# A change to a kernel

A Trainium2 kernel in raw Bass for eight cores. Each change is traced through the code before it is run; then its result is given, and at the end why.

## The inputs

From the reference program:

~~~python
kernel_name = 'mk_seq_preln_d1_jaxref_1024_db268a'
def setup_inputs(seed: int = 0):
    np.random.seed(seed)
    _w = jnp.asarray
    def _L0_attn_setup():
        import jax, jax.numpy as jnp
        import numpy as np
        NUM_HEADS = 1
        LN_EPS = 1e-05
        key = jax.random.key(seed)
        ks = jax.random.split(key, 4)
        B, L, D = (8, 4096, 1024)
        x = jax.random.normal(ks[0], (B, L, D), dtype=jnp.float32)
        qkv_w = jax.random.normal(ks[1], (3 * D, D), dtype=jnp.float32) * np.float32(np.sqrt(1.0 / D))
        qkv_b = jnp.zeros((3 * D,), dtype=jnp.float32)
        proj_w = jax.random.normal(ks[2], (D, D), dtype=jnp.float32) * np.float32(np.sqrt(1.0 / D))
        proj_b = jnp.zeros((D,), dtype=jnp.float32)
        return {'x': x, 'norm_w': jnp.ones((D,), dtype=jnp.float32), 'norm_b': jnp.zeros((D,), dtype=jnp.float32), 'qkv_w': qkv_w, 'qkv_b': qkv_b, 'proj_w': proj_w, 'proj_b': proj_b}
    _L0_attn_in = _L0_attn_setup()
    def _L0_ffn_setup():
        import jax, jax.numpy as jnp
        import numpy as np
        MANT_BITS = 8
        _PWL_X = jnp.linspace(-4.0, 4.0, 33, dtype=jnp.float32)
        _PWL_Y = 0.5 * _PWL_X * (1.0 + jax.lax.erf(_PWL_X / jnp.sqrt(jnp.float32(2.0))))
        def float2fix(x, mantissa_bits):
            s = jnp.float32(2.0 ** mantissa_bits)
            q = jnp.round(x * s) / s
            return x + jax.lax.stop_gradient(q - x)
        def pwlin_gelu_basic(x, mantissa_bits_in, mantissa_bits_out):
            xq = float2fix(x, mantissa_bits_in)
            y = jnp.interp(xq, _PWL_X, _PWL_Y)
            y = jnp.where(xq > 4.0, xq, jnp.where(xq < -4.0, jnp.float32(0.0), y))
            return float2fix(y, mantissa_bits_out)
        key = jax.random.key(seed)
        k_x, k_w1, k_b1, k_w2, k_b2 = jax.random.split(key, 5)
        dim, ff_dim = (1024, 4096)
        B, S = (32, 512)
        sc1 = 1.0 / np.sqrt(dim)
        sc2 = 1.0 / np.sqrt(ff_dim)
        return {'x': jax.random.normal(k_x, (B, S, dim), dtype=jnp.float32), 'w1': jax.random.uniform(k_w1, (dim, ff_dim), jnp.float32, -sc1, sc1), 'b1': jax.random.uniform(k_b1, (ff_dim,), jnp.float32, -sc1, sc1), 'w2': jax.random.uniform(k_w2, (ff_dim, dim), jnp.float32, -sc2, sc2), 'b2': jax.random.uniform(k_b2, (dim,), jnp.float32, -sc2, sc2)}
    _L0_ffn_in = _L0_ffn_setup()
    _d = {
        "L0_attn_x": _L0_attn_in["x"],
        "L0_attn_norm_w": _L0_attn_in["norm_w"],
        "L0_attn_norm_b": _L0_attn_in["norm_b"],
        "L0_attn_qkv_w": _L0_attn_in["qkv_w"],
        "L0_attn_qkv_b": _L0_attn_in["qkv_b"],
        "L0_attn_proj_w": _L0_attn_in["proj_w"],
        "L0_attn_proj_b": _L0_attn_in["proj_b"],
        "L0_ffn_w1": _L0_ffn_in["w1"],
        "L0_ffn_b1": _L0_ffn_in["b1"],
        "L0_ffn_w2": _L0_ffn_in["w2"],
        "L0_ffn_b2": _L0_ffn_in["b2"],
    }
    _x0 = _d["L0_attn_x"]
    _d["L0_attn_x"] = jax.random.normal(jax.random.fold_in(jax.random.key(seed), 1), (16, 2048, 1024), dtype=_x0.dtype)
    del _x0
    return _d
~~~

## The kernel

This version passes the check below. Parts that the changes do not touch are left out, as marked.

~~~python
import contextlib
import numpy as np
import ml_dtypes
import concourse.bass as bass
import concourse.mybir as mybir
from concourse.bass_utils import run_bass_kernel_spmd
F32 = mybir.dt.float32
BF16 = mybir.dt.bfloat16
I32 = mybir.dt.int32
AF = mybir.ActivationFunctionType
ALU = mybir.AluOpType
AX = mybir.AxisListType
T = 4096
TB = 2048
NB = 16
D = 1024
FF = 4096
NF = 32
LAG = 5
SCALE = float(np.float32(1.0) / np.float32(np.sqrt(np.float32(2048.0))))
EPS = 1e-5
BASE = 1152
CAP = 229344
OFF_Z = BASE
OFF_WQ = OFF_Z + 32768
OFF_WK = OFF_WQ + 16384
OFF_P = OFF_WK + 16384
OFF_GW = OFF_P + 16384
OFF_WV = OFF_GW + 16384
OFF_TM = OFF_WV + 16384
OFF_ZT = OFF_TM + 16384
OFF_N = OFF_ZT + 32768
OFF_EZ = OFF_N + 16384
OFF_RING = OFF_EZ + 4096
OFF_RB = OFF_RING + 6 * 4096
OFF_NW = OFF_RB + 4096
OFF_ROWS = OFF_NW + 4096
OFF_BVR = OFF_ROWS + 4096
OFF_SMALL = OFF_BVR + 2048
DTB = {F32: 4, BF16: 2, I32: 4}
LO = [0, 1, 2, 3]
HI = [4, 5, 6, 7]
XB = [LO, HI]
YB = [HI, LO]
G_GROUPS = [(0, 512, 1024, 0, 0), (1, 640, 1024, 1, 0), (7, 896, 1024, 1, 384), (2, 768, 1024, 2, 0),
            (6, 768, 1024, 2, 256), (3, 896, 1024, 3, 0), (5, 640, 1024, 3, 128), (3, 384, 896, 4, 0),
            (2, 256, 768, 5, 0), (4, 512, 1024, 6, 0), (1, 128, 640, 7, 0), (0, 0, 512, 8, 0)]
G_BANK = [[0, 1, 2, 3, 7, 6, 0, 5, 4], [2, 3, 1, 2, 3, 0, 1, 2, 3]]
G_SLOTS = [[0], [1, 2], [3, 4], [5, 6], [7], [8], [9], [10], [11]]
OUT0_SLOTS = {0: [0, 1], 1: [2], 2: [3], 3: [4], 4: [5], 6: [6], 7: [7], 8: [8]}
TR_PLACE = {7: (1, 0), 6: (2, 0), 5: (3, 0), 4: (0, 0), 3: (0, 512), 2: (3, 640), 1: (2, 768)}
def h_bank(n):
    return 4 + (n % 4 if n < 32 else n % 2)
def build_program():
    nc = bass.Bass("TRN2", target_bir_lowering=False, dynamic_dma_scratch_size=1024)
    def din(name, shape, dtype=F32):
        return nc.dram_tensor(name, shape, dtype, kind="ExternalInput").ap()
# ... lines 58 to 60 left out
    wv_h = din("wv_h", [8, 128, 1024])
    p_h = din("p_h", [8, 128, 1024])
    w1_h = din("w1_h", [32, 128, 1024])
    w2_h = din("w2_h", [32, 128, 1024])
# ... lines 65 to 73 left out
    ys = nc.dram_tensor("ys", [T, D], F32, kind="ExternalOutput").ap()
    zscr = nc.dram_tensor("zscr", [T, D], BF16, kind="Internal").ap()
    z2scr = nc.dram_tensor("z2scr", [T, D], BF16, kind="Internal").ap()
    x1scr = nc.dram_tensor("x1scr", [T, D], F32, kind="Internal").ap()
    with contextlib.ExitStack() as stack:
        E = stack.enter_context
        def sb(name, shape, dtype, off):
            need = DTB[dtype]
            for s_ in shape[1:]:
                need *= s_
            assert off + need <= CAP, (name, off, need)
            return nc.alloc_sbuf_tensor_at(name, list(shape), dtype, offset=off)
        Z = sb("Z", [128, 16, 1024], BF16, OFF_Z)
        wq = sb("wq", [128, 8, 1024], BF16, OFF_WQ)
        wk = sb("wk", [128, 8, 1024], BF16, OFF_WK)
        pw = sb("pw", [128, 8, 1024], BF16, OFF_P)
        gm = sb("gm", [128, 8, 1024], BF16, OFF_GW)
        wsm = sb("wsm", [128, 8, 1024], BF16, OFF_GW)
# ... lines 92 to 125 left out
        def small(name, shape, dtype=F32):
            need = DTB[dtype]
            for s_ in shape[1:]:
                need *= s_
            off = small_next[0]
            small_next[0] = off + (need + 31) // 32 * 32
            return sb(name, shape, dtype, off)
# ... lines 133 to 150 left out
        mx = small("mx", [128, 16])
        mxb = small("mxb", [128, 16])
        su = small("su", [128, 16])
        rc = small("rc", [128, 16])
        sc = small("sc", [128, 8])
        colq = small("colq", [128, 8, 2], BF16)
        colk = small("colk", [128, 8, 2], BF16)
        bvn = small("bvn", [128, 8])
        bvs = small("bvs", [128, 8])
        ceps = small("ceps", [128, 1])
        ceps2 = small("ceps2", [128, 1])
        c025 = small("c025", [128, 1])
        ones = small("ones", [128, 1])
        warm = small("warm", [128, 1])
        pf = E(nc.psum_tensor("pf", [128, 4096], F32))
        def bank(i, n=512, off=0):
            return pf[:, 512 * i + off:512 * i + off + n]
        def bank16(i):
            return pf[:, 512 * i:512 * (i + 1)].bitcast(BF16)
        names = ["d_const", "d_nwb", "d_nbb", "d_rows", "d_pb", "d_b2", "d_zst", "d_zt",
                 "pe_g", "pe_tr", "pe_t1", "pe_sum", "pe_mv", "pe_s", "pe_m", "pe_n", "pe_rb", "pe_out",
                 "pe_h", "pe_y", "pe_o",
                 "v_set", "v_bn", "v_st", "v_sr", "v_nms", "v_ap", "v_a12", "v_g", "v_t1", "v_sc", "v_col", "v_rows",
                 "v_max", "v_mb", "v_bv", "v_bvs", "v_bvr", "v_rc", "v_w", "v_m", "v_n", "v_rb",
                 "v_x1", "v_bn2", "v_st2", "v_sr2", "v_bits", "v_ar", "v_mul", "v_h", "v_u", "v_o",
                 "a_sd", "a_z", "a_wk", "a_sdx", "a_tr", "a_t1", "a_exp", "a_m", "a_n", "a_tl", "a_sd2",
                 "a_z2", "a_k", "a_g", "a_i",
                 "g_acc", "g_nms2", "g_wq", "g_p", "g_wv", "g_rb", "g_w1", "g_w2", "g_d", "g_b2"]
        S = {n: E(nc.semaphore(n)) for n in names}
        d_ring = [E(nc.semaphore(f"d_ring{i}")) for i in range(6)]
        d_x1st = [E(nc.semaphore(f"d_x1st{i}")) for i in range(4)]
        d_z2st = [E(nc.semaphore(f"d_z2st{i}")) for i in range(2)]
        d_z2cm = [E(nc.semaphore(f"d_z2cm{i}")) for i in range(2)]
        d_xh = [E(nc.semaphore(f"d_xh{i}")) for i in range(6)]
        d_out = [E(nc.semaphore(f"d_out{i}")) for i in range(6)]
        d_xin = [E(nc.semaphore(f"d_xin{i}")) for i in range(16)]
        d_wkin = [E(nc.semaphore(f"d_wkin{i}")) for i in range(8)]
        d_w2 = [E(nc.semaphore(f"d_w2{i}")) for i in range(4)]
        U_WQ, U_WV, U_P, U_X1 = 0, 8, 16, 24
        U_O = [40, 104]
        U_W1, U_W2A = 56, 88
        def landed(eng, u):
            eng.wait_ge(d_ring[u % 6], 16 * (u // 6 + 1))
        def sync_program(s):
            def wait_slot(u):
                p = u - 6
                if p < U_WV:
                    s.wait_ge(S["g_wq"], p - U_WQ + 1)
                elif p < U_P:
                    s.wait_ge(S["g_wv"], p - U_WV + 1)
                    s.wait_ge(S["v_bv"], p - U_WV + 1)
                elif p < U_X1:
                    s.wait_ge(S["g_p"], p - U_P + 1)
                elif p < U_O[0]:
                    s.wait_ge(S["a_z"], 16 + p - U_X1 + 1)
                elif p < U_W1:
                    s.wait_ge(S["a_tl"], p - U_O[0] + 1)
                elif p < U_W2A:
                    s.wait_ge(S["g_w1"], p - U_W1 + 1)
                elif p < U_O[1]:
                    s.wait_ge(S["g_w2"], p - U_W2A + 1)
                else:
                    s.wait_ge(S["a_tl"], 16 + p - U_O[1] + 1)
            def load(u, src):
                if u >= 6:
                    wait_slot(u)
                s.dma_start(out=ring[u % 6][:], in_=src).then_inc(d_ring[u % 6], 16)
            def store_z(t):
                s.dma_start(out=zscr[128 * t:128 * (t + 1), :], in_=Z[:, t % 16, :]).then_inc(S["d_zst"], 16)
            def load_zt(b, js):
                for j in js:
                    s.dma_start(out=zt[:, j, :], in_=zscr[TB * b:TB * (b + 1), 128 * j:128 * (j + 1)],
                                transpose=True).then_inc(S["d_zt"], 16)
            def load_z2cm(c):
                for j in range(8):
                    s.dma_start(out=z2cm[c % 2][:, j, :],
                                in_=z2scr[512 * c:512 * (c + 1), 128 * j:128 * (j + 1)],
                                transpose=True).then_inc(d_z2cm[c % 2], 16)
            def x_tile(g):
                return xs[128 * g:128 * (g + 1), :]
            for t in range(16):
                s.dma_start(out=xin[t][:], in_=x_tile(t)).then_inc(d_xin[t], 16)
            for j in range(6):
                load(U_WQ + j, wq_h[j])
            s.dma_start(out=nwb[:], in_=nwb_h).then_inc(S["d_nwb"], 16)
            for dst, src in ((ident[:], ident_h), (cols[:], cols_h), (c2[:], c2_h)):
                s.dma_start(out=dst, in_=src).then_inc(S["d_const"], 16)
            for j in range(6, 8):
                load(U_WQ + j, wq_h[j])
            for j in range(8):
                s.wait_ge(S["a_z"], j + 1)
                s.dma_start(out=wkin[j][:], in_=wk_h[j]).then_inc(d_wkin[j], 16)
            s.dma_start(out=nbb[:], in_=nbb_h).then_inc(S["d_nbb"], 16)
            for j in range(6):
                load(U_WV + j, wv_h[j])
            s.dma_start(out=bq2[:], in_=bq2_h).then_inc(S["d_rows"], 16)
            s.dma_start(out=bk2[:], in_=bk2_h).then_inc(S["d_rows"], 16)
            for t in range(16):
                s.wait_ge(S["a_z"], t + 1)
                store_z(t)
            for j in range(6, 8):
                load(U_WV + j, wv_h[j])
            s.dma_start(out=rbb[:], in_=pbb_h).then_inc(S["d_pb"], 16)
            for j in range(8):
                load(U_P + j, p_h[j])
            s.wait_ge(S["a_wk"], 8)
            s.wait_ge(S["d_zst"], 256)
            load_zt(0, range(2))
            for t in range(6):
                load(U_X1 + t, x_tile(16 + t))
            load_zt(0, range(2, 8))
            for t in range(16):
                s.wait_ge(S["a_z"], 16 + t + 1)
                store_z(16 + t)
                if t < 10:
                    load(U_X1 + t + 6, x_tile(16 + t + 6))
                else:
                    load(U_O[0] + t - 10, x_tile(t - 10))
            def store_z2(g):
                s.wait_ge(S["a_z2"], g + 1)
                s.dma_start(out=z2scr[128 * g:128 * (g + 1), :], in_=z2b[g % 2][:]).then_inc(d_z2st[g % 2], 16)
            def out_stores(b):
                for m in range(16):
                    g = 16 * b + m
                    if m < 10:
                        load(U_O[b] + m + 6, x_tile(g + 6))
                    s.wait_ge(S["v_x1"], g + 1)
                    s.dma_start(out=x1scr[128 * g:128 * (g + 1), :], in_=xo[g % 4][:]).then_inc(d_x1st[g % 4], 16)
                    if m >= 1:
                        store_z2(g - 1)
                store_z2(16 * b + 15)
            out_stores(0)
            for k in range(6):
                load(U_W1 + k, w1_h[k])
            s.wait_ge(S["pe_out"], 16)
            s.wait_ge(S["d_zst"], 512)
            s.dma_start(out=bq2[:], in_=bq2_h).then_inc(S["d_rows"], 16)
            s.dma_start(out=bk2[:], in_=bk2_h).then_inc(S["d_rows"], 16)
            s.wait_ge(S["g_rb"], 16)
            s.wait_ge(S["v_x1"], 16)
            s.dma_start(out=rbb[:], in_=pbb_h).then_inc(S["d_pb"], 16)
            load_zt(1, range(8))
            for k in range(6, 32):
                load(U_W1 + k, w1_h[k])
            s.wait_ge(S["pe_s"], 16)
            s.wait_ge(S["v_g"], 24)
# ... lines 297 to 299 left out
            for k in range(16):
                load(U_W2A + k, w2_h[k])
            for m in range(6):
                load(U_O[1] + m, x_tile(16 + m))
            out_stores(1)
            s.wait_ge(S["g_rb"], 32)
            s.dma_start(out=b2b[:], in_=b2b_h).then_inc(S["d_b2"], 16)
            s.wait_ge(S["a_tl"], 32)
# ... lines 308 to 311 left out
            def half_tile(ap, c, k):
                r = 128 * (4 * c + k % 4)
                return ap[r:r + 128, 512 * (k // 4):512 * (k // 4 + 1)]
            def load_half(n):
                if n >= 6:
                    s.wait_ge(d_out[n % 6], 16 * (n // 6))
                s.dma_start(out=xh[n % 6][:], in_=half_tile(x1scr, n // 8, n % 8)).then_inc(d_xh[n % 6], 16)
# ... lines 319 to 321 left out
            for n in range(64):
                c, k = n // 8, n % 8
                if k == 0 and c < 6:
                    s.wait_ge(S["pe_h"], 32 * (c + 1))
                    load_z2cm(c + 2)
# ... lines 327 to 332 left out
        def tensor_program(t):
            def g_mm(b, idx, tile, start, stop):
                row, c0, c1, gb_, off = G_GROUPS[idx]
                first = off == 0
                return t.matmul(bank(G_BANK[b][gb_], c1 - c0, off), Z[:, tile, 128 * row:128 * (row + 1)],
                                Z[:, tile, c0:c1], start=start, stop=stop, skip_group_check=not first)
            def transposes(b, j):
                if j == 7 or b == 1:
                    t.wait_ge(S["d_const"], 48)
                bk, off = TR_PLACE[j]
                out = bank16(bk)
                for i in range(j):
                    mm = t.transpose(out[:, off + 128 * i:off + 128 * (i + 1)], gm[:, i, 128 * j:128 * (j + 1)],
                                     ident[:])
                mm.then_inc(S["pe_tr"], 1)
            def col_sums(b, bk):
                t.wait_ge(S["g_acc"], 15 * (b + 1))
                for j in range(8):
                    mm = t.matmul(bank(bk, 1, j), acc[:, 128 * j:128 * (j + 1)], ones[:], start=True, stop=True)
                mm.then_inc(S["pe_sum"], 1)
            def t1_tile(b, i):
                h, d = i // 8, 7 - i % 8 if b == 0 else i % 8
                if b == 0 and h == 0 and d < 7:
                    t.wait_ge(S["a_tr"], 7 - d)
                if i >= 4:
                    q = i - 4
                    t.wait_ge(S["v_t1"] if q % 2 else S["a_t1"], 8 * b + q // 2 + 1)
                for j in range(8):
                    if b == 0 and h == 0 and d == 7:
                        t.wait_ge(S["g_wq"], j + 1)
                    mm = t.matmul(bank(YB[b][3 - i % 4]), gm[:, j, 128 * d:128 * (d + 1)],
                                  wq[:, j, 512 * h:512 * (h + 1)], start=(j == 0), stop=(j == 7))
                mm.then_inc(S["pe_t1"], 1)
            def matvecs(b):
# ... lines 367 to 372 left out
                for h in range(2):
                    for j in range(8):
                        if b == 0 and h == 0:
                            t.wait_ge(S["a_wk"], j + 1)
                        mm = t.matmul(pf[0:2, 512 * XB[b][2 + h]:512 * XB[b][2 + h] + 512], colk[:, j, :],
                                      wk[:, j, 512 * h:512 * (h + 1)], start=(j == 0), stop=(j == 7))
                    mm.then_inc(S["pe_mv"], 1)
            def scores(b):
                t.wait_ge(S["a_t1"], 8 * (b + 1))
                t.wait_ge(S["v_t1"], 8 * (b + 1))
                for qt in range(8):
                    pair = YB[b][2 * (qt % 2)]
                    if qt >= 2:
                        t.wait_ge(S["a_exp"], 8 * b + qt - 1)
                    for d in range(8):
                        for h in range(2):
                            t.matmul(bank(pair + h), t1m[:, d, 128 * qt:128 * (qt + 1)],
                                     wk[:, d, 512 * h:512 * (h + 1)], start=(d == 0), stop=False)
                    if qt == 0:
                        t.wait_ge(S["v_rows"], 4 * (b + 1))
                    for h in range(2):
                        mm = t.matmul(bank(pair + h), rq[0:2, 128 * qt:128 * (qt + 1)],
                                      rk[0:2, 512 * h:512 * (h + 1)], start=False, stop=True)
                    mm.then_inc(S["pe_s"], 1)
            def wait_m(b, i):
                t.wait_ge(S["v_m"] if i % 2 else S["a_m"], 8 * b + i // 2 + 1)
            def m_stage(b):
                for qt in range(8):
                    t.wait_ge(S["v_w"], 8 * b + qt + 1)
                    if b == 0:
                        t.wait_ge(S["g_p"], qt + 1)
                    for i in range(4):
                        mm = t.matmul(bank(XB[b][i]), wsm[:, qt, 128 * (i // 2):128 * (i // 2 + 1)],
                                      pw[:, qt, 512 * (i % 2):512 * (i % 2 + 1)], start=(qt == 0), stop=(qt == 7))
                        if qt == 7:
                            mm.then_inc(S["pe_m"], 1)
                for i in range(4, 16):
                    if i >= 8:
                        wait_m(b, i - 8)
                    kt, h = i // 2, i % 2
                    bk = (XB[b] + YB[b])[i % 8]
                    for qt in range(8):
                        mm = t.matmul(bank(bk), wsm[:, qt, 128 * kt:128 * (kt + 1)],
                                      pw[:, qt, 512 * h:512 * (h + 1)], start=(qt == 0), stop=(qt == 7))
                    mm.then_inc(S["pe_m"], 1)
            def wait_n_slot(b, s):
                if s in (8, 9):
                    t.wait_ge(S["v_rb"], 2 * b + s - 7)
                else:
                    j = s if s < 8 else s - 2
                    t.wait_ge(S["v_n"] if j % 2 else S["a_n"], 8 * b + j // 2 + 1)
            def n_stage(b):
                ring_banks = XB[b] + YB[b]
                for i in range(8, 12):
                    wait_m(b, i)
                for kt in range(8):
                    if b == 0:
                        t.wait_ge(S["g_wv"], kt + 1)
                    wait_m(b, 2 * kt)
                    wait_m(b, 2 * kt + 1)
# ... lines 433 to 455 left out
            def out_tile(b, m):
                g = 16 * b + m
                pair = YB[b][2 * (m % 2)]
                if m >= 2:
                    t.wait_ge(S["v_x1"], g - 1)
                for d in range(8):
                    for h in range(2):
                        mm = t.matmul(bank(pair + h), zt[:, d, 128 * m:128 * (m + 1)],
                                      nn[:, d, 512 * h:512 * (h + 1)], start=(d == 0), stop=(d == 7))
                mm.then_inc(S["pe_out"], 1)
            def wait_n_all(b):
                t.wait_ge(S["a_n"], 8 * (b + 1))
                t.wait_ge(S["v_n"], 8 * (b + 1))
                t.wait_ge(S["d_zt"], 128 * (b + 1))
            t.wait_ge(S["v_set"], 1)
            tile_order = [0, 1, 2, 3, 4, 5, 6, 7, 8, 10, 11]
            for c in range(16):
                t.wait_ge(S["a_z"], c + 1)
                for idx in tile_order:
                    mm = g_mm(0, idx, c, start=(c == 0 and G_GROUPS[idx][4] == 0), stop=(c == 15))
                    if c == 15:
                        mm.then_inc(S["pe_g"], 1)
# ... lines 478 to 508 left out
            def gram_slot(k):
                if k < 3:
                    wait_n_slot(0, [10, 11, 17][k])
                elif k == 5:
                    t.wait_ge(S["v_sc"], 2)
                else:
# ... lines 515 to 549 left out
            def w1_col(ft, j):
                o = 512 * (j % 2) + 128 * (ft % 4)
                return slice(o, o + 128)
            HALF1_BANKS = [6, 7]
            def y_tile(c, ft, tt):
                q, r = ft // 8, ft % 8
                return yt[:, r, q, tt, :] if c % 2 == 0 else yt[:, r, tt, q, :]
            def ffn1(c, ft):
                n = 32 * c + ft
                if n >= 34:
                    t.wait_ge(S["a_k"], n - 1)
                elif n >= 4:
                    t.wait_ge(S["a_k"], n - 3)
                for j in range(8):
                    mm = t.matmul(bank(h_bank(n)), w1[:, 4 * (ft // 4) + j // 2, w1_col(ft, j)],
                                  z2cm[c % 2][:, j, :], start=(j == 0), stop=(j == 7))
                mm.then_inc(S["pe_h"], 1)
            def first_half(c, ft):
                t.wait_ge(S["a_i"], 32 * c + ft + 1)
                if c == 0 and ft < 16:
                    t.wait_ge(S["g_w2"], ft + 1)
                elif c == 0 and ft % 4 == 0:
                    t.wait_ge(d_w2[ft // 4 - 4], 64)
                for tt in range(4):
                    if ft == 0 and c >= 1:
                        t.wait_ge(S["v_u"], 8 * (c - 1) + tt + 1)
                    elif ft == 0 and tt == 0:
                        t.wait_ge(S["v_x1"], 32)
                    mm = t.matmul(bank(tt), y_tile(c, ft, tt), w2[:, ft, 0:512], start=(ft == 0), stop=(ft == 31))
                    if ft == 31:
                        mm.then_inc(S["pe_o"], 1)
            def second_half(c, tt, r):
                if r == 0:
                    if tt >= 2:
                        t.wait_ge(S["v_u"], 8 * c + 4 + tt - 1)
                    elif c >= 1:
                        t.wait_ge(S["v_u"], 8 * (c - 1) + 4 + tt + 3)
                    else:
# ... lines 588 to 590 left out
                for q in range(4):
                    mm = t.matmul(bank(HALF1_BANKS[tt % 2]), y_tile(c, 8 * q + r, tt), w2[:, 8 * q + r, 512:1024],
                                  start=(r == 0 and q == 0), stop=(r == 7 and q == 3))
                mm.then_inc(S["pe_y"], 1)
            for c in range(8):
                if c == 0:
                    t.wait_ge(S["g_w1"], 32)
                t.wait_ge(d_z2cm[c % 2], 128 * (c // 2 + 1))
                for ft in range(32):
                    ffn1(c, ft)
                    if c == 0:
                        if 24 <= ft < 27:
                            first_half(0, 2 * ft - 32)
                            first_half(0, 2 * ft - 31)
                        elif ft >= 8:
                            first_half(0, ft - 8 if ft < 24 else ft - LAG)
                    elif ft < LAG:
                        second_half(c - 1, 0, ft)
                        first_half(c - 1, 32 - LAG + ft)
                    elif ft < 10:
                        for grp in (2 * ft - LAG, 2 * ft - LAG + 1):
                            second_half(c - 1, grp // 8, grp % 8)
                    elif ft < 15:
                        first_half(c, 2 * ft - 20)
                        first_half(c, 2 * ft - 19)
# ... lines 616 to 629 left out
        def vector_program(v):
# ... lines 631 to 648 left out
            def finish_stats(g):
                v.wait_ge(S["a_sd"], g + 1)
                v.reciprocal(out=sr[:, g:g + 1], in_=sd[:, g:g + 1]).then_inc(S["v_sr"], 1)
                v.wait_ge(S["v_sr"], g + 1)
                v.tensor_scalar(out=nms[:, g:g + 1], in0=mv[:, g, 0:1], scalar1=sr[:, g:g + 1], scalar2=-1.0,
                                op0=ALU.mult, op1=ALU.mult).then_inc(S["v_nms"], 1)
            def residual_scales(b):
                o = slice(16 * b, 16 * (b + 1))
                v.wait_ge(S["a_sdx"], b + 1)
                v.reciprocal(out=sx[:, o], in_=sdx[:, o]).then_inc(S["v_ap"], 1)
                v.wait_ge(S["v_ap"], b + 1)
                v.tensor_scalar(out=A1[:, o], in0=sx[:, o], scalar1=1.0, scalar2=None, op0=ALU.add)
                v.scalar_tensor_tensor(out=A2[:, o], in0=mv[:, o, 0], scalar=-1.0, in1=sx[:, o],
                                       op0=ALU.mult, op1=ALU.mult).then_inc(S["v_a12"], 1)
            def gram_evict(b, k):
                if b == 0 and k == 0:
                    v.wait_ge(S["d_nwb"], 16)
                    v.wait_ge(S["d_const"], 48)
                v.wait_ge(S["pe_g"], [1, 3, 5, 7, 8, 9, 12, 12, 12][k] if b == 0 else 12 + G_SLOTS[k][-1] + 1)
                for idx in G_SLOTS[k]:
                    row, c0, c1, gb_, off = G_GROUPS[idx]
                    v.scalar_tensor_tensor(out=gm[:, row, c0:c1], in0=bank(G_BANK[b][gb_], c1 - c0, off),
                                           scalar=nwc[:, row:row + 1], in1=nwb[:, c0:c1],
                                           op0=ALU.mult, op1=ALU.mult).then_inc(S["v_g"], 1)
            def t1_evict(b, i):
                h, d = i // 8, 7 - i % 8 if b == 0 else i % 8
                if b == 1 and h == 0:
                    v.wait_ge(d_x1st[d // 2], 64)
                    v.wait_ge(S["a_z2"], 12 + d // 2 + 1)
                v.wait_ge(S["pe_t1"], 16 * b + i + 1)
                v.tensor_copy(out=t1m[:, d, 512 * h:512 * (h + 1)],
                              in_=bank(YB[b][3 - i % 4])).then_inc(S["v_t1"], 1)
# ... lines 681 to 693 left out
            def rows(b):
# ... lines 695 to 703 left out
                for h in range(2):
                    o = 512 * XB[b][2 + h]
                    v.wait_ge(S["pe_mv"], 4 * b + 2 + h + 1)
                    v.tensor_tensor(out=rk[:, 512 * h:512 * (h + 1)], in0=pf[0:2, o:o + 512],
                                    in1=bk2[:, 512 * h:512 * (h + 1)], op=ALU.add).then_inc(S["v_rows"], 1)
            def softmax_tile(b, qt, between):
                n = 8 * b + qt
                pair = YB[b][2 * (qt % 2)]
# ... lines 712 to 723 left out
            def bias_v(j):
                u = U_WV + j
                landed(v, u)
                if j == 0:
                    v.wait_ge(S["d_nbb"], 16)
                else:
                    v.wait_ge(S["v_bv"], j)
                v.scalar_tensor_tensor(out=junk[:], in0=ring[u % 6][:], scalar=1.0, in1=nbb[:], op0=ALU.mult,
                                       op1=ALU.mult, accum_out=bvn[:, j:j + 1]).then_inc(S["v_bv"], 1)
            def bias_v_rows():
                v.wait_ge(S["v_bv"], 8)
                v.tensor_tensor(out=bvs[:], in0=bvn[:], in1=bvc, op=ALU.add).then_inc(S["v_bvs"], 1)
                v.wait_ge(S["v_bvs"], 1)
                for j in range(8):
                    v.tensor_scalar(out=bvr[:, j, :], in0=ident[:], scalar1=0.0, scalar2=bvs[:, j:j + 1],
                                    op0=ALU.mult, op1=ALU.add).then_inc(S["v_bvr"], 1)
            def m_evict(b, i):
                v.wait_ge(S["pe_m"], 16 * b + i + 1)
                v.tensor_copy(out=mm_[:, i // 2, 512 * (i % 2):512 * (i % 2 + 1)],
                              in_=bank((XB[b] + YB[b])[i % 8])).then_inc(S["v_m"], 1)
            def n_evict(b, i):
                s = i if i < 8 else i + 2
                v.wait_ge(S["pe_n"], 16 * b + i + 1)
                v.tensor_scalar(out=nn[:, i // 2, 512 * (i % 2):512 * (i % 2 + 1)],
                                in0=bank((XB[b] + YB[b])[s % 8]), scalar1=nwc[:, i // 2:i // 2 + 1],
                                scalar2=None, op0=ALU.mult).then_inc(S["v_n"], 1)
            def rb_evict(b):
                v.wait_ge(S["d_pb"], 16 * (b + 1))
                for h in range(2):
                    v.wait_ge(S["pe_rb"], 2 * b + h + 1)
                    v.tensor_tensor(out=rbb[:, 512 * h:512 * (h + 1)], in0=bank(XB[b][h]),
                                    in1=rbb[:, 512 * h:512 * (h + 1)], op=ALU.add).then_inc(S["v_rb"], 1)
            def x1_tile(b, m):
                g = 16 * b + m
                pair = YB[b][2 * (m % 2)]
                v.wait_ge(S["pe_out"], g + 1)
                v.wait_ge(S["g_rb"], g + 1)
                v.tensor_tensor(out=xo[g % 4][:], in0=pf[:, 512 * pair:512 * pair + 1024], in1=xo[g % 4][:],
                                op=ALU.add).then_inc(S["v_x1"], 1)
            def x1_scale(g):
                v.wait_ge(S["a_sd2"], g + 1)
                v.reciprocal(out=sr2[:, g:g + 1], in_=sd2[:, g:g + 1]).then_inc(S["v_sr2"], 1)
            def x1_stats(g):
                v.wait_ge(S["v_x1"], g + 1)
                if g >= 2:
                    v.wait_ge(S["v_st2"], g - 1)
                else:
                    v.wait_ge(S["v_st"], 32)
                for h in range(2):
                    v.bn_stats(out=bn[g % 2][:, h, :], in_=xo[g % 4][:, 512 * h:512 * (h + 1)]
                               ).then_inc(S["v_bn2"], 1)
                v.wait_ge(S["v_bn2"], 2 * g + 2)
                v.bn_aggr(out=mv2[:, g, :], in_=bn[g % 2][:]).then_inc(S["v_st2"], 1)
            def out_stage(b):
                for m in range(16):
                    if b == 0:
                        for k in OUT0_SLOTS.get(m, []):
                            gram_evict(1, k)
                        if m == 0:
                            columns(1, 0)
                    x1_tile(b, m)
                    if m >= 1:
                        x1_scale(16 * b + m - 1)
                    x1_stats(16 * b + m)
                x1_scale(16 * b + 15)
# ... lines 789 to 846 left out
            def low_bits(n):
                v.wait_ge(S["a_k"], n + 1)
                if n >= 4:
                    v.wait_ge(S["a_i"], n - 3)
                elif n >= 2:
                    v.wait_ge(d_z2st[n - 2], 256)
                v.tensor_scalar(out=rbits[n % 4][:], in0=kb[n % 3][:], scalar1=63, scalar2=None,
                                op0=ALU.bitwise_and).then_inc(S["v_bits"], 1)
            def high_bits(n):
                v.wait_ge(S["v_bits"], n + 1)
                v.tensor_scalar(out=kb[n % 3][:], in0=kb[n % 3][:], scalar1=-64, scalar2=None,
                                op0=ALU.bitwise_and).then_inc(S["v_ar"], 1)
            def weigh(n):
                v.wait_ge(S["g_d"], n + 1)
                v.scalar_tensor_tensor(out=gb[n % 2][:], in0=rbits[n % 4][:], scalar=4.0, in1=gb[n % 2][:],
                                       op0=ALU.mult, op1=ALU.mult).then_inc(S["v_mul"], 1)
            def interpolate(n):
                v.wait_ge(S["v_mul"], n + 1)
                v.scalar_tensor_tensor(out=rbits[n % 4][:], in0=ga[n % 2][:], scalar=256.0, in1=gb[n % 2][:],
                                       op0=ALU.mult, op1=ALU.add).then_inc(S["v_h"], 1)
            def out_half(n):
                c, h, tt = n // 8, (n % 8) // 4, n % 4
                if h == 0:
                    v.wait_ge(S["pe_o"], 4 * c + tt + 1)
                elif c == 7 and tt < 2:
                    v.wait_ge(S["pe_y"], 32 * c + 12 + 4 * tt)
                else:
                    v.wait_ge(S["pe_y"], 32 * c + 8 * (tt + 1))
                if n == 0:
                    v.wait_ge(S["g_b2"], 1)
                    v.wait_ge(S["a_tl"], 32)
                if n >= 2:
# ... lines 879 to 886 left out
            for n in range(258):
# ... lines 888 to 896 left out
                if n < 256:
                    if c >= 2 and ft == 0:
                        out_half(8 * (c - 2) + 7)
                    elif c >= 1 and ft in out_steps:
                        out_half(8 * (c - 1) + out_steps[ft])
                    elif n == 255:
                        out_half(55)
            for n in range(56, 64):
                out_half(n)
        def scalar_program(a):
            a.wait_ge(S["v_set"], 1)
            a.activation(out=warm[:], in_=ceps[:], func=AF.Sqrt)
            def std(g):
                a.wait_ge(S["v_st"], g + 1)
                a.activation(out=sd[:, g:g + 1], in_=mv[:, g, 1:2], func=AF.Sqrt, bias=ceps2[:],
                             scale=float(1.0 + EPS)).then_inc(S["a_sd"], 1)
            def normalise(g, u):
# ... lines 914 to 920 left out
                if g == 16:
                    a.wait_ge(S["pe_g"], 12)
                    a.wait_ge(S["d_zst"], 256)
                    a.wait_ge(S["g_acc"], 15)
                a.activation(out=Z[:, g % 16, :], in_=src[:], func=AF.Identity, bias=nms[:, g:g + 1],
                             scale=sr[:, g:g + 1]).then_inc(S["a_z"], 1)
            def std_residual(b):
                o = slice(16 * b, 16 * (b + 1))
                a.wait_ge(S["v_st"], 16 * (b + 1))
                a.activation(out=sdx[:, o], in_=mv[:, o, 1], func=AF.Sqrt, bias=ceps[:],
                             scale=1.0).then_inc(S["a_sdx"], 1)
            def mirror(b, j):
                bk, off = TR_PLACE[j]
                a.wait_ge(S["pe_tr"], 7 * b + 8 - j)
                a.activation(out=gm[:, j, 0:128 * j], in_=bank16(bk)[:, off:off + 128 * j], func=AF.Copy,
                             scale=1.0).then_inc(S["a_tr"], 1)
            def t1_evict(b, i):
                h, d = i // 8, 7 - i % 8 if b == 0 else i % 8
                if b == 1 and h == 0:
                    a.wait_ge(d_x1st[d // 2], 64)
                    a.wait_ge(S["a_z2"], 12 + d // 2 + 1)
                a.wait_ge(S["pe_t1"], 16 * b + i + 1)
                a.activation(out=t1m[:, d, 512 * h:512 * (h + 1)], in_=bank(YB[b][3 - i % 4]), func=AF.Copy,
                             scale=1.0).then_inc(S["a_t1"], 1)
            def exponentials(b):
                if b == 0:
                    a.wait_ge(S["pe_sum"], 1)
                else:
                    a.wait_ge(d_z2st[0], 128)
                    a.wait_ge(d_z2st[1], 128)
                for qt in range(8):
                    n = 8 * b + qt
                    pair = YB[b][2 * (qt % 2)]
                    a.wait_ge(S["v_mb"], n + 1)
                    if qt >= 2:
                        a.wait_ge(S["v_w"], n - 1)
                    a.activation(out=eb[n % 2][:], in_=pf[:, 512 * pair:512 * pair + 1024], func=AF.Exp,
                                 bias=mxb[:, n:n + 1], scale=SCALE,
                                 accum_out=su[:, n:n + 1]).then_inc(S["a_exp"], 1)
            def m_evict(b, i):
                a.wait_ge(S["pe_m"], 16 * b + i + 1)
                a.activation(out=mm_[:, i // 2, 512 * (i % 2):512 * (i % 2 + 1)],
                             in_=bank((XB[b] + YB[b])[i % 8]), func=AF.Copy, scale=1.0).then_inc(S["a_m"], 1)
            def n_evict(b, i):
                s = i if i < 8 else i + 2
                a.wait_ge(S["pe_n"], 16 * b + i + 1)
                if i == 0:
                    a.wait_ge(S["v_bv"], 8)
                    a.wait_ge(S["v_rows"], 4 * (b + 1))
                a.activation(out=nn[:, i // 2, 512 * (i % 2):512 * (i % 2 + 1)],
                             in_=bank((XB[b] + YB[b])[s % 8]), func=AF.Copy,
                             scale=nwc[:, i // 2:i // 2 + 1]).then_inc(S["a_n"], 1)
            def residual(b, m):
                g = 16 * b + m
                u = U_O[b] + m
                landed(a, u)
                if m == 0:
# ... lines 978 to 985 left out
            def std2(g):
                a.wait_ge(S["v_st2"], g + 1)
                a.activation(out=sd2[:, g:g + 1], in_=mv2[:, g, 1:2], func=AF.Sqrt, bias=ceps[:],
                             scale=1.0).then_inc(S["a_sd2"], 1)
            def normalise2(b, g):
                m = g - 16 * b
                a.wait_ge(S["g_nms2"], g + 1)
                if m == 0:
                    a.wait_ge(S["pe_sum"], 2)
                    a.wait_ge(S["v_w"], 8 * (b + 1))
                if m >= 2:
                    a.wait_ge(d_z2st[g % 2], 128 * b + 16 * (m // 2))
                a.activation(out=z2b[g % 2][:], in_=xo[g % 4][:], func=AF.Identity, bias=nms2[:, g:g + 1],
                             scale=sr2[:, g:g + 1]).then_inc(S["a_z2"], 1)
            def hidden(n):
                if n == 0:
                    a.wait_ge(S["v_set"], 2)
                a.wait_ge(S["pe_h"], n + 1)
                if n >= 3:
                    a.wait_ge(S["a_g"], n - 2)
                a.activation(out=kb[n % 3][:], in_=bank(h_bank(n)), func=AF.Identity,
                             bias=b1x[:, n % 32:n % 32 + 1], scale=256.0).then_inc(S["a_k"], 1)
            def gelus(n):
                a.wait_ge(S["v_ar"], n + 1)
                if n >= 2:
                    a.wait_ge(S["v_h"], n - 1)
                a.activation(out=ga[n % 2][:], in_=kb[n % 3][:], func=AF.Gelu, scale=float(2.0 ** -8))
                a.activation(out=gb[n % 2][:], in_=kb[n % 3][:], func=AF.Gelu, bias=c025[:],
                             scale=float(2.0 ** -8)).then_inc(S["a_g"], 1)
            def activations(n):
                c, q, r = n // 32, n % 32 // 8, n % 8
                a.wait_ge(S["v_h"], n + 1)
                if c >= 1:
                    a.wait_ge(S["pe_y"], n - 31)
                a.activation(out=yt[:, r, q, :, :] if c % 2 == 0 else yt[:, r, :, q, :],
                             in_=rbits[n % 4][:].rearrange("p (a b) -> p a b", a=4), func=AF.Copy,
                             scale=1.0).then_inc(S["a_i"], 1)
            def out_stage(b):
                residual(b, 0)
                residual(b, 1)
                for m in range(16):
                    if b == 0 and m == 11:
                        for j in (7, 6, 5, 4):
                            mirror(1, j)
                    if b == 0 and m == 13:
                        for j in (3, 2, 1):
                            mirror(1, j)
                    if m + 2 < 16:
                        residual(b, m + 2)
                    if m >= 1:
                        normalise2(b, 16 * b + m - 1)
                    if b == 1 and m == 15:
                        hidden(0)
                    std2(16 * b + m)
            def cast_wk(j):
                a.wait_ge(d_wkin[j], 16)
                a.activation(out=wk[:, j, :], in_=wkin[j][:], func=AF.Copy, scale=1.0).then_inc(S["a_wk"], 1)
# ... lines 1043 to 1059 left out
            for i in range(8):
                m_evict(0, 2 * i)
                std(16 + i)
                if i >= 1:
                    normalise(16 + i - 1, U_X1 + i - 1)
            for i in range(8):
                n_evict(0, 2 * i)
                std(24 + i)
                normalise(23 + i, U_X1 + 7 + i)
            normalise(31, U_X1 + 15)
            std_residual(1)
            out_stage(0)
# ... lines 1072 to 1091 left out
        def gpsimd_program(g_):
            def accumulate(b, ks):
                if b == 1:
                    g_.wait_ge(S["v_w"], 8)
                for k in ks:
                    t0 = k + 1
                    g_.wait_ge(S["a_z"], 16 * b + t0 + 1)
                    if k >= 1:
                        g_.wait_ge(S["g_acc"], 15 * b + k)
                    g_.tensor_tensor(out=acc[:], in0=Z[:, 0, :] if k == 0 else acc[:], in1=Z[:, t0, :],
                                     op=ALU.add).then_inc(S["g_acc"], 1)
            def cast(dst, u, sem):
                landed(g_, u)
                g_.tensor_copy(out=dst, in_=ring[u % 6][:]).then_inc(S[sem], 1)
            def add_row(b, m):
                g = 16 * b + m
                g_.wait_ge(S["a_tl"], g + 1)
                g_.tensor_tensor(out=xo[g % 4][:], in0=xo[g % 4][:], in1=rbb[:], op=ALU.add).then_inc(S["g_rb"], 1)
            def out_stage(b):
                g_.wait_ge(S["v_rb"], 2 * (b + 1))
                add_row(b, 0)
                add_row(b, 1)
                for m in range(17):
                    if m >= 1:
                        g = 16 * b + m - 1
                        g_.wait_ge(S["v_sr2"], g + 1)
                        g_.tensor_scalar(out=nms2[:, g:g + 1], in0=mv2[:, g, 0:1], scalar1=sr2[:, g:g + 1],
                                         scalar2=-1.0, op0=ALU.mult, op1=ALU.mult).then_inc(S["g_nms2"], 1)
                    if m + 2 < 16:
                        add_row(b, m + 2)
            accumulate(0, range(7))
            for j in range(8):
                cast(wq[:, j, :], U_WQ + j, "g_wq")
            accumulate(0, range(7, 15))
            for j in range(8):
                cast(wv[:, j, :], U_WV + j, "g_wv")
            for j in range(8):
                cast(pw[:, j, :], U_P + j, "g_p")
            accumulate(1, range(15))
            out_stage(0)
            g_.wait_ge(S["pe_g"], 24)
            g_.wait_ge(S["d_zst"], 512)
            for k in range(32):
                if k == 16:
                    g_.wait_ge(S["pe_mv"], 8)
                if k == 24:
                    g_.wait_ge(S["pe_s"], 16)
                cast(w1[:, k, :], U_W1 + k, "g_w1")
            g_.wait_ge(S["pe_m"], 32)
            for k in range(16):
                cast(w2[:, k, :], U_W2A + k, "g_w2")
            out_stage(1)
            def load_w2(k):
                g_.dma_start(out=w2[:, k, :], in_=w2_h[k]).then_inc(d_w2[k // 4 - 4], 16)
            g_.wait_ge(S["pe_n"], 32)
            load_w2(16)
            load_w2(17)
            for n in range(256):
                g_.wait_ge(S["a_g"], n + 1)
                g_.tensor_tensor(out=gb[n % 2][:], in0=gb[n % 2][:], in1=ga[n % 2][:],
                                 op=ALU.subtract).then_inc(S["g_d"], 1)
                if n == 6:
                    for i in range(4):
                        g_.wait_ge(d_x1st[i], 128)
                    g_.wait_ge(S["a_z2"], 32)
                if n < 14:
                    load_w2(18 + n)
                if n == 24:
                    g_.wait_ge(S["d_b2"], 16)
                    g_.tensor_scalar(out=b2b[:], in0=b2b[:], scalar1=256.0, scalar2=None,
                                     op0=ALU.mult).then_inc(S["g_b2"], 1)
        blk = E(nc.Block())
        blk.sync(sync_program)
# ... lines 1165 to 1169 left out
_CACHE = {}
def kernel(L0_attn_x, L0_attn_norm_w, L0_attn_norm_b, L0_attn_qkv_w, L0_attn_qkv_b,
           L0_attn_proj_w, L0_attn_proj_b, L0_ffn_w1, L0_ffn_b1, L0_ffn_w2, L0_ffn_b2):
    def f32(a):
        return np.ascontiguousarray(np.asarray(a, dtype=np.float32))
# ... lines 1175 to 1179 left out
    def bcast(row):
        return np.ascontiguousarray(np.broadcast_to(row[None, :], (128, D)))
    def col(vec):
        return vec.reshape(-1, 128).T
    com = dict(
        wq_h=f32(qkv_w[0:D].T).reshape(8, 128, D),
        wk_h=f32(qkv_w[D:2 * D].T).reshape(8, 128, D),
        wv_h=f32(qkv_w[2 * D:3 * D]).reshape(8, 128, D),
        p_h=f32(p.T).reshape(8, 128, D),
        w1_h=f32(w1.reshape(4, 2, 128, 8, 512).transpose(3, 0, 2, 1, 4)).reshape(32, 128, 1024),
        w2_h=w2.reshape(32, 128, D),
# ... lines 1191 to 1211 left out
~~~

## The check

Each version is built for the chip and then run in the instruction-level simulator with its race detector on. The run must end, and the outputs must be finite and agree with the reference within bounds. A version can fail by a data race, a semaphore race, a deadlock, NaN or inf, wrong values, a read of memory that it has not written, or a refusal by the build. The simulator fills memory that was never written with NaN and refuses most reads of bytes that still belong to an earlier tile. The race detector takes semaphore waits and drains, with what follows from them, as order. Queue order serves between TensorE's matmuls and transposes, except in the row-tile case below; on another engine it does not order a compute instruction's write after an earlier compute instruction's read, whatever the distance. It also counts as data races, when nothing orders them, two engines on one PSUM bank and 32-partition quadrant, reads included; two matmuls from different row tiles of one tiling mode into one bank and quadrant; and two Pool instructions in which different Q7 cores both read or both write the same 16 partitions, the cores being counted from each operand's start partition. A wait on an engine's compute instruction covers its earlier compute instructions. Most reads of SBUF or PSUM bytes last written under another tensor's name are refused, padding included.

## Change 1, to the kernel above

~~~diff
--- before.py
+++ after.py
@@ -175,7 +175,7 @@
                  "v_x1", "v_bn2", "v_st2", "v_sr2", "v_bits", "v_ar", "v_mul", "v_h", "v_u", "v_o",
                  "a_sd", "a_z", "a_wk", "a_sdx", "a_tr", "a_t1", "a_exp", "a_m", "a_n", "a_tl", "a_sd2",
                  "a_z2", "a_k", "a_g", "a_i",
-                 "g_acc", "g_nms2", "g_wq", "g_p", "g_wv", "g_rb", "g_w1", "g_w2", "g_d", "g_b2"]
+                 "g_acc", "g_nms2", "g_wq", "g_wv", "g_rb", "g_w1", "g_w2", "g_d", "g_b2"]
         S = {n: E(nc.semaphore(n)) for n in names}
         d_ring = [E(nc.semaphore(f"d_ring{i}")) for i in range(6)]
         d_x1st = [E(nc.semaphore(f"d_x1st{i}")) for i in range(4)]
@@ -185,10 +185,11 @@
         d_out = [E(nc.semaphore(f"d_out{i}")) for i in range(6)]
         d_xin = [E(nc.semaphore(f"d_xin{i}")) for i in range(16)]
         d_wkin = [E(nc.semaphore(f"d_wkin{i}")) for i in range(8)]
+        d_p = [E(nc.semaphore(f"d_p{i}")) for i in range(2)]
         d_w2 = [E(nc.semaphore(f"d_w2{i}")) for i in range(4)]
-        U_WQ, U_WV, U_P, U_X1 = 0, 8, 16, 24
-        U_O = [40, 104]
-        U_W1, U_W2A = 56, 88
+        U_WQ, U_WV, U_X1 = 0, 8, 16
+        U_O = [32, 96]
+        U_W1, U_W2A = 48, 80
         def landed(eng, u):
             eng.wait_ge(d_ring[u % 6], 16 * (u // 6 + 1))
         def sync_program(s):
@@ -196,11 +197,9 @@
                 p = u - 6
                 if p < U_WV:
                     s.wait_ge(S["g_wq"], p - U_WQ + 1)
-                elif p < U_P:
+                elif p < U_X1:
                     s.wait_ge(S["g_wv"], p - U_WV + 1)
                     s.wait_ge(S["v_bv"], p - U_WV + 1)
-                elif p < U_X1:
-                    s.wait_ge(S["g_p"], p - U_P + 1)
                 elif p < U_O[0]:
                     s.wait_ge(S["a_z"], 16 + p - U_X1 + 1)
                 elif p < U_W1:
@@ -251,14 +250,11 @@
             for j in range(6, 8):
                 load(U_WV + j, wv_h[j])
             s.dma_start(out=rbb[:], in_=pbb_h).then_inc(S["d_pb"], 16)
-            for j in range(8):
-                load(U_P + j, p_h[j])
             s.wait_ge(S["a_wk"], 8)
             s.wait_ge(S["d_zst"], 256)
-            load_zt(0, range(2))
+            load_zt(0, range(8))
             for t in range(6):
                 load(U_X1 + t, x_tile(16 + t))
-            load_zt(0, range(2, 8))
             for t in range(16):
                 s.wait_ge(S["a_z"], 16 + t + 1)
                 store_z(16 + t)
@@ -399,8 +395,8 @@
             def m_stage(b):
                 for qt in range(8):
                     t.wait_ge(S["v_w"], 8 * b + qt + 1)
-                    if b == 0:
-                        t.wait_ge(S["g_p"], qt + 1)
+                    if b == 0 and qt % 4 == 0:
+                        t.wait_ge(d_p[qt // 4], 64)
                     for i in range(4):
                         mm = t.matmul(bank(XB[b][i]), wsm[:, qt, 128 * (i // 2):128 * (i // 2 + 1)],
                                       pw[:, qt, 512 * (i % 2):512 * (i % 2 + 1)], start=(qt == 0), stop=(qt == 7))
@@ -1126,7 +1122,7 @@
             for j in range(8):
                 cast(wv[:, j, :], U_WV + j, "g_wv")
             for j in range(8):
-                cast(pw[:, j, :], U_P + j, "g_p")
+                g_.dma_start(out=pw[:, j, :], in_=p_h[j]).then_inc(d_p[j // 4], 16)
             accumulate(1, range(15))
             out_stage(0)
             g_.wait_ge(S["pe_g"], 24)
~~~

### Trace

1. The hunks in order.
 - Names: `"g_p"` leaves the list.
 - Semaphores: `d_p` (two) is added; `U_P` goes; `U_X1` 24→16, `U_O` [40,104]→[32,96], `U_W1` 56→48, `U_W2A` 88→80.
 - `wait_slot`: the `g_p` branch goes; the `g_wv`/`v_bv` branch now covers p in 8..15.
 - Sync stream: eight `load(U_P + j, p_h[j])` go; `load_zt(0, range(8))` now precedes the six x loads.
 - `m_stage`: the `g_p` wait becomes `d_p[qt // 4]` ≥ 64 at qt 0 and 4.
 - GpSimd: eight casts into `pw` become eight DMAs from `p_h` into `pw`, SWDGE.

2. Legality of the new DMA. `pw` is BF16 [128, 8, 1024]; `p_h` is `din("p_h", [8, 128, 1024])`, F32 by default. The transfer is [128,1024] to [128,1024] with a cast. The Trainium skill's DMA page ties a cast during DMA to GpSimd issue, and this is issued there. `load_w2` does the same from `w2_h`, also F32 by its `din`, into `w2[:, k, :]`. Shape and dtype are legal. The host array is still `f32(p.T).reshape(8, 128, D)`, so values match the former cast up to the DMA's rounding to bf16, which `load_w2` also relies on.

3. Descriptor room. `dynamic_dma_scratch_size=1024` is small; do eight DMAs back to back fit? Each moves 128 rows over 16 engines. In the w2 phase, `load_w2(16)` and `load_w2(17)` come back to back, then one per n, paced by `a_g`. Eight at once is a larger burst. How the software ring is throttled when full is not stated for this size; the Trainium skill lists overflow of the carveout as a hang cause for complex patterns. These rows are 4 KiB contiguous. No printed line makes eight exceed a limit; the point remains a small uncertainty.

4. Who else uses the `pw` bytes? OFF_P = OFF_WK + 16384, 16384 bytes. Could a tensor aliased there still be in use when the DMA lands? Early tensors such as `xin[t]` and `wkin[j]` have left-out offsets. Sixteen xin tiles take 64 KiB at 4 KiB each, wkin 32 KiB. Before the change, GpSimd wrote pw with `cast`, after `landed(g_, U_P + j)`. That chain gave: load U_P+0 = unit 16 has `wait_slot` p=10, so `g_wv` ≥ 3 and `v_bv` ≥ 3, and sync had already passed `a_z` ≥ 16 in the store_z loop. Those orders reached GpSimd through the ring semaphore. Now GpSimd reaches its DMA with only its own waits: `accumulate(0, range(7, 15))` waits `a_z` ≥ 16 at k=14 (t0=15), then eight wv casts with `landed(g_, 8..15)`.

5. What do those waits cover? `a_z` ≥ 16 means every normalise of tiles 0..15 has completed, so reads of xin by ScalarE are done. VectorE's reads of xin (stats) precede via `v_st`→`a_sd`→`v_nms`→`a_z`. So xin aliasing under pw is closed. wkin: loaded after `a_z` ≥ j+1, read by `cast_wk`, which increments `a_wk`. If wkin[j] lay under pw, old casts would need `a_wk`; the former loads of U_P came before `s.wait_ge(S["a_wk"], 8)`, so sync had no `a_wk` wait of its own then. Did `v_bv` carry anything of it? bias_v waits `d_nbb` and the ring, and `nbb` is issued after the wkin DMAs without waiting on their casts. `load(U_WV)` units wait `g_wq`. So the old version had no printed order of cast_wk before pw writes, except through VectorE or ScalarE program order before a_z. wkin is therefore not under pw, or the passing version would race, barring order through VectorE's own left-out sequence.

6. `v_bv` carry. The old cast of pw j ran after `v_bv` ≥ j+3 up to 8; the new DMA does not wait on `v_bv`. Which VectorE work preceding bias_v could touch pw bytes? VectorE's accesses to xin in stats are covered by step 5. `junk`, written by bias_v, has a left-out offset. If `junk` overlapped `pw[:, 0, :]`, then the old cast of j=0 at `v_bv` ≥ 3 would race bias_v 3..7. So junk is likely elsewhere.

7. Is `a_z` ≥ 16 completion carried from the cast to the DMA? The wait sits on GpSimd's queue; the DMA issues later on that queue, after the wait was met. `v_bv` and `g_wv` need no part. pw's first reader is m_stage with `d_p[0]` ≥ 64 (four DMAs × 16) and `d_p[1]` ≥ 64 at qt=4. Each semaphore's full sum is 64, so no partial count meets it. For b=1, no wait is needed since PE queue already passed both, and pw is not rewritten.

8. Does anything else depended on `g_p`? Printed users are m_stage, wait_slot, and cast. Left-out lines could name it, but then the build would throw a KeyError; the names in the listed left-out places cannot be seen. `OFF_P` reuse later: w2 or w1 spread over these bytes; gpsimd's `g_.wait_ge(S["pe_m"], 32)` guards w2 after m_stage. The pw DMA write is ordered before via PE's `d_p` waits and `pe_m`, which GpSimd waits before w2 casts. w1 casts wait `pe_g` 24, `pe_mv` 8, `pe_s` 16; if w1 covered pw, b=1's m_stage reads would race already.

9. Ring renumbering. Units: wq 0..7, wv 8..15, x1 16..31, out0 32..47, w1 48..79, w2 80..95, out1 96..111. All contiguous. Slot waits: u=16, p=10: `g_wv` ≥ 3, `v_bv` ≥ 3. u=21, p=15: both ≥ 8. u=22, p=16: `a_z` ≥ 17. u=32, p=26: `a_z` ≥ 27, at t=10 after waiting 27. u=38, p=32: `a_tl` ≥ 1. u=54, p=48: `g_w1` ≥ 1. u=86, p=80: `g_w2` ≥ 1. u=102, p=96: `a_tl` ≥ 17. All correct. Shift of 8 changes u%6 by 2, and printed users take u through `landed(eng, u)` and `ring[u % 6]`; `normalise(16 + i - 1, U_X1 + i - 1)` uses the symbol.

10. VectorE's stats of x1 ring tiles: does the slot wait on `a_z` cover stats? Yes, by `v_st`→`a_sd`→`v_nms`→`a_z`. Stats passes units in left-out lines, probably with U_X1.

11. Order on sync: does moving all of `load_zt(0, ...)` ahead deadlock? The DMAs wait nothing beyond `a_wk` ≥ 8 and `d_zst` ≥ 256. Does zt overlay live bytes then? `load_zt(0, range(2))` came at that point before; j=2..7 came after x loads 16..21, old units 24..29, whose `wait_slot` required `g_p` ≥ 3..8, hence `g_wv` 8, `v_bv` 8, `g_acc` 15 through GpSimd order. OFF_ZT spans 32768; zt[:, j] is 4096 bytes each, j=2..7 covering 24 KiB. Which tensors lie there? xin and wkin probably; xin is closed by `d_zst` (after a_z 16), wkin by `a_wk` 8. wkin's 32 KiB matches zt's 32 KiB.

12. Could `nbb` or `junk` lie under zt[2:]? nbb is read by bias_v until `v_bv` = 8. Old x loads 24..29 gave `g_p` ≥ 8, and pw loads carried `v_bv` ≥ 8 (u=21, p=15). The new zt DMAs have reached only `load(U_WV + 7)`, p=9, `g_wv` ≥ 2, no `v_bv` at all. If nbb or junk sit in zt[2:], a race follows. The old split at 2 is curious: it holds j=0,1 back from nothing but issues 2..7 after x loads. In the old code, by the a_wk wait, all U_P loads had been issued, so `v_bv` ≥ 8 already held before `load_zt(0, range(2))`. Thus the removal of the U_P loads strips `v_bv` ≥ 3..8 from every zt write, j=0 included. nbb and junk offsets are in left-out lines; OFF_NW + 4096 = OFF_ROWS gives nwb its own 4 KiB, while no such constant exists for nbb or junk.

13. Candidates for nbb and junk are TM, N, EZ, RB, ZT. rbb is loaded before U_P, after `v_bv` none, so nbb is not rbb. With N idle, there is room outside ZT. ScalarE's `a.wait_ge(S["v_bv"], 8)` in n_evict at i=0, right before writing `nn`, points to nbb or junk under `nn` at OFF_N; `v_rows` there likewise guards nearby bytes. That explicit wait closes the suspicion as far as lines allow.

14. Deadlock test: m_stage needs d_p; GpSimd reaches it after wv casts, whose units 14, 15 need `g_wv` ≥ 2 and earlier. x loads need `v_bv` ≥ 8, which VectorE reaches from landed 8..15. No cycle printed.

15. Forecast: a pass. The riskiest access is the earlier zt and pw writes no longer behind `v_bv`; `a_z` ≥ 16, `a_wk` 8 and `d_zst` close the printed aliases, and n_evict's wait places the bias buffers under `nn`. A data race on a hidden alias is the remaining danger.

Verdict before the run: it passes the check (chance of passing: 73 in 100).

### Result

The version passed the check. It also gave the right result on a Trainium2 chip.

## Why change 1 passed

A near version failed with a semaphore race:

~~~text
SemaphoreRace: Pool (I-15117) waits for semaphore $227 d_p0 >= 16, which can be met by Pool (I-15113) (incremented it to 16) and also by Pool (I-15116) (incremented it to 64): on hardware the wait may pass after either.
~~~

From that version to this one:

~~~diff
--- before.py
+++ after.py
@@ -1123,6 +1123,4 @@
                 cast(wv[:, j, :], U_WV + j, "g_wv")
             for j in range(8):
-                if j >= 4:
-                    g_.wait_ge(d_p[0], 16 * (j - 3))
                 g_.dma_start(out=pw[:, j, :], in_=p_h[j]).then_inc(d_p[j // 4], 16)
             accumulate(1, range(15))
~~~

The change holds where it could most easily have broken, in the counting on `d_p`. Pool issues eight DMAs into `pw`, each `.then_inc(d_p[j // 4], 16)`. Four share `d_p[0]` and four share `d_p[1]`, so each semaphore ends at 64. The only printed waits are `t.wait_ge(d_p[qt // 4], 64)` at `qt` 0 and 4 of `b == 0`. Only all four DMAs together reach 64, so no partial count can satisfy either wait.

The near version added `g_.wait_ge(d_p[0], 16 * (j - 3))` for `j >= 4`, that is, waits for 16, 32, 48 and 64. At the first wait all four `d_p[0]` DMAs were already issued. The message says the wait at I-15117 for `>= 16` can be met by I-15113, and also by I-15116, which takes the count to 64. Those are likely the DMAs of `j` 0 and 3. Removing the wait leaves only the full-sum waits.

The rule comes from the message, and the Trainium skill's DMA page agrees: with several DMAs in flight on one semaphore, an intermediate count does not tell which has landed.

If input tiles lie under `pw`, which the printed lines do not show, the order comes from `accumulate(0, range(7, 15))`, whose last `a_z` wait is for 16, ahead of the DMAs on Pool's queue.

The trace in hindsight. Step 7 decided it: four increments of 16 against one wait for 64. Step 12 is false in "no `v_bv` at all": unit 15 has p = 9, and that branch of `wait_slot` also waits `v_bv` ≥ 9 − 8 + 1 = 2. Step 13 repeats it in "after `v_bv` none": the `rbb` load follows the same wait, so ≥ 2. Step 6 in "the new DMA does not wait on `v_bv`" and step 15 in "no longer behind `v_bv`" overstate it too: the `pw` DMAs follow the cast of unit 15, whose load waited `v_bv` ≥ 2, and the `zt` DMAs follow that wait on the sync queue. What is lost is `v_bv` 3 to 8. Step 5 is false in "`load(U_WV)` units wait `g_wq`": units 8 to 13 do, but 14 and 15 wait `g_wv` and `v_bv`. Steps 4 to 6 and 10 to 13 lean on left-out offsets or VectorE lines; placing `nbb` or `junk` under `nn` was a guess. The result settles step 3's doubt, in that the eight DMAs run with no wait written between them, and shows no race on the hidden aliases; where those buffers lie stays unknown.

To carry over. When casts are replaced by several DMAs that share a semaphore, check that every wait on it asks for the full sum of the DMAs that may have been issued by then, leaving out only those ordered after the ones it counts, because a smaller count can otherwise be met by different DMAs.
